# A change to a kernel

A Trainium2 kernel in raw Bass. Each change is traced through the code before it is run; then its result is given, and at the end why.

## The inputs

From the reference program:

~~~python
kernel_name = 'mk_cond_seq_d1_seqx_r2_a3c5b6'
~~~

The reference program's inputs, by name, type and shape:

~~~text
x: float32 [2, 2048, 576]
cond_1152: float32 [2, 576]
L0_cond_w_mod: float32 [576, 3456]
L0_cond_b_mod: float32 [3456]
L0_cond_w_qkv: float32 [576, 1728]
L0_cond_b_qkv: float32 [1728]
L0_cond_g_q: float32 [36]
L0_cond_g_k: float32 [36]
L0_cond_w_proj: float32 [576, 576]
L0_cond_b_proj: float32 [576]
L0_cond_w1: float32 [576, 2304]
L0_cond_b1: float32 [2304]
L0_cond_w2: float32 [2304, 576]
L0_cond_b2: float32 [576]
~~~

## The kernel

This version passes the check below. Parts that the changes do not touch are left out, as marked.

~~~python
import concourse.bass as bass
import numpy as np
from concourse import mybir
from collections import namedtuple
from contextlib import ExitStack
F32 = mybir.dt.float32
F32R = mybir.dt.float32r
F16 = mybir.dt.float16
BF16 = mybir.dt.bfloat16
I32 = mybir.dt.int32
ALU = mybir.AluOpType
ACT = mybir.ActivationFunctionType
AX = mybir.AxisListType
B, N, H = 2, 2048, 576
# ... lines 15 to 22 left out
CH = 512
TPC = CH // P
NCH = N // CH
NT = N // P
# ... lines 27 to 35 left out
SP = 112
# ... lines 37 to 39 left out
STEPS = NT // 2
UNITS = GH * NCH
LAG = 3
NP = 4
# ... lines 44 to 51 left out
class Start:
# ... lines 53 to 55 left out
    def __init__(self, nc, ctx, keep, place, ps, wq, xhi, x, c, w_mod, b_mod, w_qkv, b_qkv, g_q, g_k, b2, gates_dram):
        sb = lambda n, s, d, at: place("st_" + n, s, d, at)
        sem = lambda n: ctx.enter_context(nc.semaphore("st_" + n))
# ... lines 59 to 87 left out
        self.blank, self.mean_ready, self.centred, self.high, self.low = sem("blank"), sem("mean"), sem("centred"), sem("high"), sem("low")
        self.ones_ready, self.stk_ready = sem("ones"), sem("stk_ready")
        self.w_loaded, self.w_sum, self.w_mean, self.w_centred, self.w_high, self.w_low = (
            sem("w_" + n) for n in ("loaded", "sum", "mean", "centred", "high", "low"))
# ... lines 92 to 106 left out
    def load_tail(self, sp):
        w = self.w_mod[:, 2 * H:6 * H]
        sp.dma_start(self.wm_mid[:, :], w[3 * P:4 * P, :]).then_inc(self.wm_loaded[1][1], 16)
        sp.wait_ge(self.low, 1)
# ... lines 111 to 131 left out
    def load_words(self, sp, n):
        g = self.AHEAD + n
        tail, bias = self.of_group(self.w_qkv[KF * P:H, :], g), self.of_group(bcast(self.b_qkv, 0, KT), g)
        part = lambda i, p0, p1: self.word[n][i][p0:p1, :].rearrange("p (t n) -> p t n", t=3)
        for k in range(KF):
            sp.dma_start(part(k, 0, P), self.of_group(self.w_qkv[k * P:(k + 1) * P, :], g)).then_inc(self.w_loaded, 16)
        for p0, i, src in ((0, KF, tail), (KT, KF, tail), (0, KC, tail), (KT, KC, bias)):
            sp.dma_start(part(i, p0, p0 + KT), src).then_inc(self.w_loaded, 16)
# ... lines 140 to 165 left out
    def rows_of(self, pe, s):
        nc, vecs = self.nc, (2, 4)[s]
        tiles = ([self.wm_first[:, k, :] for k in range(KC)],
                 [self.wm_low[:, k, :] for k in range(3)] + [self.wm_mid[:, :], self.wm_tail[:, :]])[s]
        for k in range(KC):
# ... lines 171 to 175 left out
            for bank, c0, c1 in ((6, 0, 512), (7, 512, H)):
                for q in range(vecs):
                    last = nc.tensor.matmul(self.ps[32 * q:32 * q + 32, bank, 0:c1 - c0], self.sT[0:rows, k, :],
                                            tiles[k][0:rows, q * H + c0:q * H + c1], start=(k == 0), stop=(k == KC - 1))
# ... lines 180 to 211 left out
        whole = self.stage[g][:, :, 0:2 * GW].rearrange("p k (e d) -> p k e d", d=HD)
# ... lines 213 to 217 left out
    def cut_high(self, act, g):
        st, cols = self.stage[g], self.group_cols(g)
        act.wait_ge(self.centred, g + 1)
        act.activation(self.wq[:, 0:KF, cols], st[:, 0:KF, :], ACT.Copy, scale=WS).then_inc(self.high, 1)
    def cut_high_tail(self, act, g):
        st, cols = self.stage[g], self.group_cols(g)
        if g:
            act.wait_ge(self.low, g)
# ... lines 226 to 229 left out
        act.activation(self.bias_hi[96:97], st[96:97, KC, :], ACT.Copy, scale=WS).then_inc(self.high, 1)
    def lower(self, out, src, hi):
        return self.nc.vector.scalar_tensor_tensor(out=out, in0=src, scalar=WS, in1=hi, op0=ALU.mult, op1=ALU.subtract)
    def cut_low(self, dve, g):
        st, cols, wq = self.stage[g], self.group_cols(g), self.wq
        dve.wait_ge(self.high, 2 * g + 1)
        self.lower(wq[:, KF:2 * KF, cols], st[:, 0:KF, :], wq[:, 0:KF, cols])
    def cut_low_tail(self, dve, g):
        st, cols, wq = self.stage[g], self.group_cols(g), self.wq
        dve.wait_ge(self.high, 2 * g + 2)
        self.lower(wq[KT:P, 8, cols], st[KT:P, KF, :], self.tails[KT:P])
        self.lower(wq[96:97, 9, cols], st[96:97, KC, :], self.bias_hi[96:97]).then_inc(self.low, 1)
# ... lines 242 to 265 left out
            last = act.activation(self.word_hi[n][96:97], word[96:97], ACT.Copy, scale=WS)
        last.then_inc(self.w_high, 1)
    def low_word(self, dve, n, i):
        cols, word, wq = self.group_cols(self.AHEAD + n), self.word[n][i], self.wq
        dve.wait_ge(self.w_high, n * self.SLICED + i + 1)
        if i < KF:
            last = self.lower(wq[:, KF + i, cols], word, wq[:, i, cols])
        elif i == KF:
            last = self.lower(wq[KT:P, 8, cols], word[KT:P], self.word_hi[n][KT:P])
        else:
            last = self.lower(wq[96:97, 9, cols], word[96:97], self.word_hi[n][96:97])
        last.then_inc(self.w_low, 1)
def split_products(xhi, xlo, w, tokens, cols, bias=True):
    for k in range(KF):
        yield xhi[:, k, tokens], w[:, k, cols]
        yield xhi[:, k, tokens], w[:, KF + k, cols]
        yield xlo[:, k, tokens], w[:, k, cols]
    yield xhi[:, KF, tokens], w[:, 8, cols]
    if bias:
        yield xlo[0:97, KF, tokens], w[0:97, 9, cols]
    else:
        yield xlo[:, KF, tokens], w[:, 8, cols]
def attention_mlp(nc, keep, place, x, c, w_mod, b_mod, w_qkv, b_qkv, g_q, g_k, b2, sums_dram, den_dram, rden_dram, y_dram, out, halves,
                  w_proj, b_proj, w1, b1, w2, gates_dram):
    with ExitStack() as ctx:
        sem = lambda n: ctx.enter_context(nc.semaphore("at_" + n))
        xf = x.rearrange("b n h -> (b n) h")
# ... lines 293 to 300 stand in the diff
        xlo = sb("xlo", [P, KC, N], F16, 55040)
        qk_even = sb("qk_even", [P, QK, N], F16, 75520)
        v32 = sb("v32", [P, 2 * NT, GH, HD], F32, 108288)
        qk_odd = sb("qk_odd", [P, QK, N], F16, 126720)
        stk = sb("stk", [P, 2, TPC, QK, P], F16, 126720)
        sq = sb("sq", [P, TPC, 2 * GW], F32, 143104)
        xc = sb("xc", [P, 2, TPC, QK, HD], F32, 147712)
        p = sb("p", [P, NP, 2 * CH], F32, 159488)
        plo = sb("plo", [P, NP, 2 * CH], F32R, 175872)
        xin = sb("xin", [P, 2 * TPC, H], F32, 159488)
        y = sb("y", [P, TPC, KC * P], F32, 177920)
        aff = sb("aff", [P, 2, CH], F32, 188160)
        v16 = sb("v16", [P, 2, NT, VP], F16, 192256)
        vr = sb("vr", [P, 2, NT, RP], F32R, 196992)
        oT = sb("oT", [VW, CH], F32, 201856)
        tstk = sb("tstk", [P, QK, P], F16, 203904)
        txc = sb("txc", [P, QK, HD], F32, 205952)
        xy = sb("xy", [P, KC * P], F32, 207104)
        nmv = sb("nmv", [P, NT, 2], F32, 209664)
        nrstd = sb("nrstd", [P, 2, NT], F32, 209792)
        tssq = sb("tssq", [P, 2, QK], F32, 209920)
        diag = sb("diag", [P, P], F16, 209984)
        nmax = sb("nmax", [P, 1], F32, 210240)
        mv = sb("mv", [P, TPC, 2], F32, 210272)
        rstd = sb("rstd", [P, 2, TPC], F32, 210304)
        ssq = sb("ssq", [P, 2, 2, TPC * QK], F32, 210336)
        stats = sb("stats", [P, TPC, 2, 6], F32, 210848)
# ... lines 328 to 338 left out
        qkv_ready, raw_ready = sem("qkv"), sem("raw")
        sq_ready, ssq_ready, msq_ready, hrstd_ready = sem("sq"), sem("ssq"), sem("msq"), sem("hrstd")
        yn_ready, yg_ready, high_ready, low_ready = sem("yn"), sem("yg"), sem("high"), sem("low")
        tq_stored = [sem(f"tq_stored{n}") for n in range(len(STORED))]
        scores_ready, exp_done, plo_ready, pv_done = sem("scores"), sem("exp"), sem("plo"), sem("pv")
        oT_ready, oT_stored = sem("oT"), sem("oT_stored")
        t_mm, t_sq, t_ssq, t_msq, t_rstd, t_yn, t_yg, t_high, t_low, t_stored = (
            sem("t_" + n) for n in ("mm", "sq", "ssq", "msq", "rstd", "yn", "yg", "high", "low", "stored"))
        n_loaded, n_stats, n_mv, n_var, n_rstd, n_y, n_whole, n_stored = (
            sem("n_" + n) for n in ("loaded", "stats", "mv", "var", "rstd", "y", "whole", "stored"))
# ... lines 349 to 364 left out
        def _(sp):
            def load_x(t):
                if t >= 2:
                    sp.wait_ge(y_ready, t - 1)
                sp.dma_start(xin[:, (t % 2) * TPC:(t % 2 + 1) * TPC, :],
                             xf[t * CH:(t + 1) * CH, :].rearrange("(i p) n -> p i n", p=P)).then_inc(x_loaded[t % 2], 16)
            def turn_heads(m):
                t, i0, i1, _, n = PARTS[m]
                sp.wait_ge(low_ready, m + 1)
                sp.wait_ge(high_ready, 2 * m + 2)
                for i in range(i0, i1):
                    sp.dma_start_transpose(qk_even[:, :, (t * TPC + i) * P:(t * TPC + i + 1) * P],
                                           stk[:, t % 2, i, :, :].rearrange("p e n -> p (e n)")).then_inc(tq_stored[n], 16)
            start.load_c(sp)
            load_x(0)
            start.load_group(sp, 0)
            start.load_first(sp)
            load_x(1)
            start.load_group(sp, 1)
            load_x(2)
            start.load_low(sp)
            load_x(3)
            start.load_tail(sp)
            start.load_b2(sp, y_ready)
            sp.wait_ge(start.rows_ready, 2)
            turn_heads(0)
            turn_heads(1)
            start.store_gates(sp)
# ... lines 393 to 401 stand in the diff
                sp.wait_ge(oT_ready, U + 1 + OT)
                sp.wait_ge(oT_stored, OS * (U + OT))
                for part, p0 in ((0, 0), (1, RW)):
                    sp.dma_start(sums_dram[part, bass.ds(C, 1), bass.ds(h * HD, HD), :].rearrange("c d t -> (c d) t"),
                                 oT[p0:p0 + HD, :]).then_inc(oT_stored, 16)
                sp.dma_start(den_dram[bass.ds(C, 1), bass.ds(h, 1), :].rearrange("c h t -> (c h) t"),
                             oT[HD:RW, :]).then_inc(oT_stored, 16)
            def load_row(r):
                sp.wait_ge(n_mv, r + 1)
                sp.dma_start(xy[:, 0:H], xf[N + r * P:N + r * P + P, :]).then_inc(n_loaded, 16)
            def unit(G, u):
                U = G * UNITS + u
                if G == STATS_IN and u >= UNITS // 2:
                    load_row(2 * u - UNITS)
                if G == Y_IN:
                    if u == 0:
                        sp.wait_ge(n_mv, NT + 1)
                    sp.wait_ge(n_stored, 16 * u + 16)
                    sp.dma_start(xy[:, 0:H], xf[bass.ds(N + u * P, P), :]).then_inc(n_loaded, 16)
                if G == HATS_IN:
                    if u == 0:
                        sp.wait_ge(n_stored, 16 * NT + 16)
                    sp.wait_ge(n_lo, u + 1)
                    sp.dma_start(xy[:, :], y_dram[bass.ds(u * P, P), :]).then_inc(ny_loaded, 16)
                i = U - SLICED * UNITS
                if 0 <= i < SLICES:
                    src = slices[i][0]
                    if i == 0:
                        sp.wait_ge(n_lo, NT + 1)
                    else:
                        sp.wait_ge(w_low, i)
                    sp.dma_start(xy[0:src.shape[0], 0:H], src).then_inc(w_loaded, 16)
                if G == 1 and u == 0:
                    sp.wait_ge(scores_ready, UNITS * STEPS)
                    sp.wait_ge(start.w_loaded, 16 * 8)
                    start.load_words(sp, 1)
                if G < GROUPS - 1:
                    sp.wait_ge(t_low, U + 2)
# ... lines 440 to 445 stand in the diff
                    load_row(2 * u - UNITS + 1)
                if 0 <= i < SLICES:
                    src, half, r0, cols = slices[i]
                    n = src.shape[0]
                    sp.wait_ge(w_low, i + 1)
                    for h, part in enumerate((word_hi, word_lo)):
                        sp.dma_start(half[h, r0:r0 + n, cols].rearrange("p (a n) -> p a n", a=2), part[0:n]).then_inc(w_stored, 16)
                if G == GROUPS - 1:
                    if u == 0:
                        sp.wait_ge(w_stored, 32 * SLICES + 32)
                    rest.sync_early(sp, u)
                if G == Y_IN:
                    sp.wait_ge(n_whole, u + 1)
                    sp.dma_start(y_dram[bass.ds(u * P, P), :], xy[:, :]).then_inc(n_stored, 16)
            for G in range(GROUPS):
                for u in range(UNITS):
                    unit(G, u)
            store_sums(GROUPS - 1, UNITS - 1)
            sp.wait_ge(oT_stored, OS * (GROUPS * UNITS + OT))
            rest.sync(sp)
        @block.gpsimd
        def _(pool):
            gate = lambda n: pool.tensor_tensor(pgate[:, n:n + 1], keep.eps[:, 0:1], keep.eps[:, 0:1], ALU.add)
            def head(Hh):
                part, h = (Hh // GH) % 2, Hh % GH
                v = v32[:, part * NT:(part + 1) * NT, h, :]
                pool.wait_ge(pv_done, max(Hh - 1, 0) * NCH * STEPS + 1)
# ... lines 473 to 478 left out
            def head_of(n, t0, t1):
                v, tiles = v32[:, t0:t1, 0, :], slice(t0, t1)
                pool.wait_ge(raw_ready, RAWS if t1 == NT else 2 * t1 // TPC)
                gate(2)
                pool.tensor_copy(vr[:, 0, tiles, 0:HD], v)
                pool.tensor_copy(v16[:, 0, tiles, 0:HD], v).then_inc(first_head, 1)
                pool.wait_ge(first_head, 2 * n + 1)
                gate(1)
                pool.tensor_tensor(v16[:, 0, tiles, RW:VW], v, v16[:, 0, tiles, 0:HD], ALU.subtract).then_inc(first_head, 1)
            def tile_power(X):
# ... lines 489 to 491 left out
                pool.tensor_tensor(tssq[:, 1, :], tssq[:, 1, :], keep.power[:, 0:QK], ALU.pow).then_inc(t_rstd, 1)
            def rstd_of(t):
# ... lines 494 to 496 left out
                pool.tensor_tensor(rstd[:, 1, :], rstd[:, 0, :], keep.power[:, 0:TPC], ALU.pow).then_inc(rstd_ready, 1)
            def power(m):
                t, i0, i1 = PARTS[m][0:3]
                cols = slice(i0 * QK, i1 * QK)
                pool.wait_ge(ssq_ready, m + 1)
                pool.tensor_tensor(ssq[:, t % 2, 1, cols], ssq[:, t % 2, 0, cols], keep.head_eps[:, cols], ALU.add).then_inc(msq_ready, 1)
                pool.wait_ge(msq_ready, m + 1)
                pool.tensor_tensor(ssq[:, t % 2, 1, cols], ssq[:, t % 2, 1, cols], keep.power[:, cols], ALU.pow).then_inc(hrstd_ready, 1)
            pool.memset(keep.ident[:, :], 0.0).then_inc(start.ident_zero, 1)
            pool.memset(keep.ident16[:, :], 0.0).then_inc(start.ident_zero, 1)
            pool.memset(keep.power[:, :], -0.5)
            pool.memset(keep.eps[:, :], EPS)
            pool.memset(keep.head_eps[:, :], HD * EPS * WS * WS)
            pool.memset(keep.ones16[:, :], 1.0).then_inc(start.ident_zero, 1)
            pool.wait_ge(start.ident_zero, 3)
            for m in (keep.ident, keep.ident16):
                last = pool.affine_select(out=m[:, :], in_=m[:, :], compare_op=ALU.not_equal, fill=1.0,
                                          base=0, pattern=[[-1, P]], channel_multiplier=1)
            last.then_inc(start.ident_done, 1)
            rstd_of(0)
            for k in range(KC):
                pool.wait_ge(aff_ready, k + 1)
                pool.tensor_copy(xhi[:, k, 0:CH], aff[:, k % 2, :]).then_inc(xhi_ready, 1)
            rstd_of(1)
            rstd_of(2)
            power(0)
            pool.wait_ge(start.low, 2)
            pool.memset(v16[:, :, :, HD:HD + 1], 1.0)
            pool.memset(vr[:, :, :, HD:HD + 1].bitcast(F32), 1.0).then_inc(start.ones_ready, 1)
            rstd_of(3)
            pool.wait_ge(start.rows_ready, 2)
            for a in range(2):
# ... lines 529 to 540 stand in the diff
                if U == Y_IN * UNITS:
                    pool.wait_ge(n_mv, NT + 1)
                    pool.tensor_tensor(nrstd[:, 0, :], nmv[:, :, 1], keep.eps[:, 0:1].broadcast_to([P, NT]), ALU.add).then_inc(n_var, 1)
                    pool.wait_ge(n_var, 1)
                    pool.tensor_tensor(nrstd[:, 1, :], nrstd[:, 0, :], keep.power[:, 0:NT], ALU.pow).then_inc(n_rstd, 1)
                if U + 1 < TILES:
                    tile_power(U + 1)
                if start.slice_at(G, u):
                    start.centre_word(pool, *start.slice_at(G, u))
                if G == GROUPS - 1:
                    rest.gpsimd_early(pool, u)
                if u % NCH == 2 and U // NCH + 1 < B * NH:
                    head(U // NCH + 1)
            rest.gpsimd(pool)
        @block.scalar
        def _(act):
            def tile_high(X):
                act.wait_ge(t_yg, X + 1)
                act.wait_ge(t_stored, 16 * X + 16)
                act.copy(tstk[:, :, 1:1 + HD], txc[:, :, :]).then_inc(t_high, 1)
            def tile_high_again():
                act.copy(tstk[:, 0:GH, 1 + 2 * HD:SW], txc[:, 0:GH, :])
                act.copy(tstk[:, GH:QK, 1 + HD:1 + 2 * HD], txc[:, GH:QK, :]).then_inc(t_high, 1)
            def tile_v(X, row, bank=tile_bank):
                act.wait_ge(t_mm, X + 1)
                act.activation(v32[:, bass.ds(row, 1), :, :].rearrange("p a h d -> p (a h d)"), bank[:, 2 * GW:3 * GW],
                               ACT.Copy, scale=1.0 / WS)
# ... lines 568 to 588 left out
            def unit(G, u, sliced=False):
# ... lines 590 to 592 left out
                X = U + 1
                tail, fresh = G < GROUPS - 1, G < GROUPS - 2 or (G == GROUPS - 2 and not at_end)
                row = (G % 2) * NT if at_end else ((G + 1) % 2) * NT + u + 1
# ... lines 596 to 608 left out
                    if tail and s == (2 if first else 1):
                        tile_high_again()
                    if fresh and s == 2:
                        tile_v(X, row, second_bank if first else tile_bank)
                    if fresh and s == 3:
                        tile_square(X, second_bank if first else tile_bank)
                    if G == HATS_IN and s == 5:
                        hats(u, range(KF))
                    if G == HATS_IN and s == 7:
                        hats(u, (KF,))
                        hats_high(u)
                    if sliced and s == 5:
                        word_high(U - SLICED * UNITS)
                    if s == 5 and start.slice_at(G, u, 1):
                        start.high_word(act, *start.slice_at(G, u, 1))
                    if G == GROUPS - 1:
                        rest.scalar_early(act, u, s)
            def affine(t, k):
                n = t * KC + k
                if n == 0:
                    act.wait_ge(start.cols_ready, 1)
                act.wait_ge(xt_ready, n + 1)
                if n >= 2:
                    act.wait_ge(xlo_ready, n - 1)
                act.activation(aff[:, n % 2, :], ps[:, 4 + n % 2, :], ACT.Identity,
                               bias=keep.cols[:, 0, 0, k:k + 1], scale=keep.cols[:, 0, 1, k:k + 1]).then_inc(aff_ready, 1)
                if t:
# ... lines 636 to 642 stand in the diff
                    act.wait_ge(high_ready, 2 * t - 2)
                act.copy(xc[:, t % 2, i0:i1, :, :].rearrange("p i e d -> p i (e d)"), ps[:, i0:i1, 0:2 * GW])
                act.activation(v32[:, t * TPC + i0:t * TPC + i1, :, :].rearrange("p i h d -> p i (h d)"),
                               ps[:, i0:i1, 2 * GW:3 * GW], ACT.Copy, scale=1.0 / WS).then_inc(raw_ready, 1)
            def square(m):
                t, i0, i1, raws, _ = PARTS[m]
                act.wait_ge(raw_ready, raws)
                if m:
                    act.wait_ge(ssq_ready, m)
                act.activation(sq[:, i0:i1, :], xc[:, t % 2, i0:i1, :, :].rearrange("p i e d -> p i (e d)"), ACT.Square).then_inc(sq_ready, 1)
            def high(m):
                t, i0, i1 = PARTS[m][0:3]
                if m == 0:
                    act.wait_ge(start.stk_ready, 2)
                if t >= 2:
                    act.wait_ge(tq_stored[t - 2], 16 * TPC)
                act.wait_ge(yg_ready, m + 1)
                part, heads = stk[:, t % 2, i0:i1, :, :], xc[:, t % 2, i0:i1, :, :]
                act.copy(part[:, :, :, 1:1 + HD], heads).then_inc(high_ready, 1)
                act.copy(part[:, :, 0:GH, 1 + 2 * HD:SW], heads[:, :, 0:GH, :])
                act.copy(part[:, :, GH:QK, 1 + HD:1 + 2 * HD], heads[:, :, GH:QK, :]).then_inc(high_ready, 1)
            act.dma_start(start.gain2[:, 0, :], bcast(g_q, 0, P)).then_inc(start.small_loaded, 16)
            act.dma_start(start.gain2[:, 1, :], bcast(g_k, 0, P)).then_inc(start.small_loaded, 16)
            act.wait_ge(start.zeroed, 1)
            act.wait_ge(start.c_loaded, 16 * 2 * B)
            act.activation(start.eT[:, :, :], start.cT[:, :, :], ACT.Exp, scale=-1.0).then_inc(start.exp_ready, 1)
            start.cut_high(act, 0)
            start.cut_high_tail(act, 0)
            start.take_rows(act, 0)
# ... lines 672 to 680 stand in the diff
            raw(1)
            square(0)
            start.cut_high(act, 1)
            start.cut_high_tail(act, 1)
            affine(2, 0)
            affine(2, 1)
            raw(2)
            affine(2, 2)
            affine(2, 3)
            affine(2, 4)
            raw(3)
            square(1)
            start.take_rows(act, 1)
            start.scale_gates(act, y_ready)
            high(0)
            affine(3, 0)
            affine(3, 1)
            raw(4)
            affine(3, 2)
            affine(3, 3)
            start.take_cols(act, 1)
            square(2)
            affine(3, 4)
            raw(5)
            square(3)
# ... lines 706 to 722 stand in the diff
                sliced = min(max(SLICES - (G - SLICED) * UNITS, 0), UNITS) if G >= SLICED else 0
                if G == GROUPS - 1:
                    for u in range(UNITS - 1):
                        unit(G, u)
                elif G < 2:
                    for u in range(0 if G else 1, start.SLICED + 2):
                        unit(G, u)
                    with act.Fori(start.SLICED + 2, UNITS - 1) as u:
                        unit(G, u)
                elif sliced in (0, UNITS):
                    with act.Fori(0, UNITS - 1) as u:
                        unit(G, u, sliced > 0)
                else:
                    with act.Fori(0, sliced) as u:
                        unit(G, u, True)
                    with act.Fori(sliced, UNITS - 1) as u:
                        unit(G, u)
                unit(G, UNITS - 1, sliced == UNITS)
            keep_oT(GROUPS * UNITS)
            rest.scalar(act)
        @block.vector
        def _(dve):
            def tile_sum(X):
                dve.wait_ge(t_sq, X + 1)
                nc.vector.tensor_reduce(tssq[:, 0, :], txc[:, :, :], AX.X, ALU.add).then_inc(t_ssq, 1)
            def tile_normal(X, bank=tile_bank):
                dve.wait_ge(t_rstd, X + 1)
                nc.vector.scalar_tensor_tensor(out=txc[:, :, :], in0=bank[:, 0:2 * GW].rearrange("p (e d) -> p e d", e=QK), scalar=HD ** 0.5,
                                               in1=bcast(tssq[:, 1, :], 2, HD), op0=ALU.mult, op1=ALU.mult).then_inc(t_yn, 1)
                dve.wait_ge(t_yn, X + 2)
                nc.vector.tensor_tensor(txc[:, 0:GH, :], txc[:, 0:GH, :], bcast(keep.gain[:, :], 1, GH), ALU.mult).then_inc(t_yg, 1)
# ... lines 754 to 768 left out
            def unit(G, u, sliced=False):
# ... lines 770 to 772 left out
                X = U + 1
                tail, fresh = G < GROUPS - 1, G < GROUPS - 2 or (G == GROUPS - 2 and not at_end)
                for s in range(STEPS):
                    n = U * STEPS + s
                    dve.wait_ge(exp_done, n + 3)
                    high = p[:, s % NP, :].bitcast(BF16).rearrange("p (n t) -> p n t", t=2)[:, :, 1]
                    nc.vector.tensor_tensor(plo[:, s % NP, :], p[:, s % NP, :], high, ALU.subtract).then_inc(plo_ready, 1)
# ... lines 780 to 785 left out
                    if fresh and s == 3:
                        tile_sum(X)
                    if fresh and s == 6:
                        tile_normal(X, second_bank if first else tile_bank)
# ... lines 790 to 798 left out
                    if G == Y_IN and s == 6:
                        if isinstance(u, int) and u == 0:
                            dve.wait_ge(n_rstd, 1)
                        dve.wait_ge(n_loaded, 16 * (NT + u + 1))
# ... lines 803 to 856 left out
            def sum_of(m):
                t, i0, i1 = PARTS[m][0:3]
                dve.wait_ge(sq_ready, m + 1)
                nc.vector.tensor_reduce(ssq[:, t % 2, 0, i0 * QK:i1 * QK], sq[:, i0:i1, :].rearrange("p i (e d) -> p i e d", e=QK), AX.X, ALU.add).then_inc(ssq_ready, 1)
            def normal(m):
                t, i0, i1 = PARTS[m][0:3]
                dve.wait_ge(hrstd_ready, m + 1)
                heads = xc[:, t % 2, i0:i1, :, :].rearrange("p i e d -> p (i e) d")
                nc.vector.scalar_tensor_tensor(out=heads, in0=heads, scalar=HD ** 0.5, in1=bcast(ssq[:, t % 2, 1, i0 * QK:i1 * QK], 2, HD),
                                               op0=ALU.mult, op1=ALU.mult).then_inc(yn_ready, 1)
                dve.wait_ge(yn_ready, m + 1)
                queries = xc[:, t % 2, i0:i1, 0:GH, :]
                nc.vector.tensor_tensor(queries, queries, bcast(bcast(keep.gain[:, :], 1, GH), 1, i1 - i0), ALU.mult).then_inc(yg_ready, 1)
            def low(m):
                t, i0, i1 = PARTS[m][0:3]
                part = stk[:, t % 2, i0:i1, :, :]
                dve.wait_ge(high_ready, 2 * m + 1)
                for e, at in ((0, 1 + HD), (GH, 1 + 2 * HD)):
                    last = nc.vector.tensor_tensor(part[:, :, e:e + GH, at:at + HD], xc[:, t % 2, i0:i1, e:e + GH, :],
                                                   part[:, :, e:e + GH, 1:1 + HD], ALU.subtract)
                last.then_inc(low_ready, 1)
# ... lines 878 to 892 left out
            low_x(1, 2)
            low_x(1, 3)
            low_x(1, 4)
            normalise(2)
            sum_of(0)
            stats_of(3)
            low_x(2, 0)
            low_x(2, 1)
            start.cut_low(dve, 1)
            start.cut_low_tail(dve, 1)
            low_x(2, 2)
            low_x(2, 3)
            low_x(2, 4)
            normalise(3)
            normal(0)
            sum_of(1)
            low(0)
            start.bias_gate(dve)
            low_x(3, 0)
            low_x(3, 1)
            low_x(3, 2)
            low_x(3, 3)
            sum_of(2)
            low_x(3, 4)
            normal(1)
            sum_of(3)
            normal(2)
# ... lines 920 to 939 stand in the diff
                        g, h, i = G * GH * NT + n, n // NT, n % NT
                        dve.wait_ge(g_scores, g + 1)
                        nc.vector.tensor_reduce(nmax[:, 0:1], ps[:, 0:NCH, :].rearrange("p a n -> p (a n)"), AX.X, ALU.max,
                                                negate=True).then_inc(g_max, 1)
                        dve.wait_ge(g_max, g + 2)
                        nc.vector.tensor_scalar(diag[:, :], keep.ident16[:, :], nmax[:, 0:1], None, ALU.mult).then_inc(g_diag, 1)
                        dve.wait_ge(g_row, g + 1)
                        nc.vector.tensor_copy(qkT[G % 2][0:1, bass.ds(h, 1), bass.ds(i * P, P)].rearrange("p a n -> p (a n)"),
                                              hat_bank[0:1, 0:P]).then_inc(g_done, 1)
                    dve.nop()
                sliced = min(max(SLICES - (G - SLICED) * UNITS, 0), UNITS) if G >= SLICED else 0
                if G in (STATS_IN, Y_IN, GROUPS - 1):
                    for u in range(UNITS - 1):
                        unit(G, u)
                elif sliced in (0, UNITS):
                    with dve.Fori(0, UNITS - 1) as u:
                        unit(G, u, sliced > 0)
                else:
                    with dve.Fori(0, sliced) as u:
                        unit(G, u, True)
                    with dve.Fori(sliced, UNITS - 1) as u:
                        unit(G, u)
                unit(G, UNITS - 1, sliced == UNITS)
            rest.vector(dve)
        @block.tensor
        def _(pe):
            def scores(G, U, h, qc, s):
# ... lines 967 to 972 left out
            def sums(U, h, s):
                pe.wait_ge(plo_ready, U * STEPS + s + 1)
                for a in range(2):
                    high = p[:, s % NP, a * CH:(a + 1) * CH].bitcast(BF16).rearrange("p (n t) -> p n t", t=2)[:, :, 1]
                    nc.tensor.matmul(acc[0:VW, bass.ds((U % 2) * CH, CH)],
                                     v16[:, h % 2, 2 * s + a, 0:VW], high,
# ... lines 979 to 984 left out
            def tile_products(X, t, G, some, bank=tile_bank):
                ops = list(split_products(xhi, xlo, wq, bass.ds(t * P, P), slice(None)))
                g = G % NG
                if some.start == 0:
                    if isinstance(t, int) and t == 0 and G in (1, 2, 3):
                        pe.wait_ge(*((start.low, 2) if G == 1 else (start.w_low, start.SLICED * (G - 1))))
# ... lines 991 to 997 left out
                                            start=(n == 0), stop=(n == len(ops) - 1))
                if some.stop == len(ops):
                    last.then_inc(t_mm, 1)
            def hat_turns(u, ks):
                pe.wait_ge(ny_loaded, 16 * u + 16)
                if KF in ks:
                    pe.wait_ge(n_aff, u * KC + KF)
                for k in ks:
                    last = nc.tensor.transpose(hat_bank[:, (k % KF) * P:(k % KF + 1) * P], xy[:, k * P:(k + 1) * P], keep.ident[:, :])
                last.then_inc(n_turned, 1)
            def turn(t, ks):
                for k in ks:
                    n = t * KC + k
                    if k == 0:
                        pe.wait_ge(y_ready, t + 1)
                    if n >= 2:
                        pe.wait_ge(aff_ready, n - 1)
                    for i in range(TPC):
                        last = nc.tensor.transpose(ps[:, 4 + n % 2, i * P:(i + 1) * P], y[:, i, k * P:(k + 1) * P], keep.ident[:, :])
                    last.then_inc(xt_ready, 1)
            def product(t, i):
                if t and i == 0:
                    pe.wait_ge(xlo_ready, (t + 1) * KC)
                if t and i % 2 == 0:
                    pe.wait_ge(raw_ready, 2 * t - 1 + i // 2)
                t0 = (t * TPC + i) * P
                ops = list(split_products(xhi, xlo, wq, slice(t0, t0 + P), slice(None)))
# ... lines 1025 to 1031 stand in the diff
                    nc.tensor.matmul(mm_bank(0)[:, 0:3 * GW], l[:, k, 0:P], r[:, 0:3 * GW], start=first, stop=last)
                for k in range(KF):
                    pe.wait_ge(xlo_ready, k + 1)
                    if k == 0:
                        pe.wait_ge(start.high, 1)
                    one(xhi, wq[:, k, :], k, first=(k == 0))
                    one(xlo, wq[:, k, :], k)
                pe.wait_ge(start.low, 1)
                for k in range(KF):
                    one(xhi, wq[:, KF + k, :], k)
                pe.wait_ge(xlo_ready, KC)
                one(xhi, wq[:, 8, :], KF)
                one(xlo[0:97], wq[0:97, 9, :], KF, last=True)
            pe.wait_ge(start.silu_ready, 1)
            start.rows_of(pe, 0)
            pe.wait_ge(start.ident_done, 1)
# ... lines 1048 to 1057 stand in the diff
            turn(2, (0, 1))
            product(1, 1)
            turn(2, (2, 3))
            product(1, 2)
            turn(2, (4,))
            product(1, 3)
            start.rows_of(pe, 1)
            product(2, 0)
            turn(3, (0, 1))
            product(2, 1)
            start.turn_rows(pe, 1)
            turn(3, (2, 3))
            product(2, 2)
            turn(3, (4,))
            product(2, 3)
            for i in range(TPC):
                product(3, i)
            pe.wait_ge(start.cols_ready, 2)
            tile_products(0, 0, 1, range(0, 14))
            tile_products(1, 1, 1, range(0, 14), second_bank)
            pe.wait_ge(start.gain_step, 4)
            pe_unsafe = pe.value_load(keep.unsafe[0:1, 0:1], min_val=0, max_val=1)
            def attend(G, h, qc):
                u = h * NCH + qc
                U = G * UNITS + u
                fixed = isinstance(qc, int)
                first, at_end = fixed and U == 0, fixed and u == UNITS - 1
                fresh = G < GROUPS - 2 or (G == GROUPS - 2 and not at_end)
                for s in range(STEPS):
                    if first and s == 0:
                        pe.wait_ge(raw_ready, RAWS)
                        pe.wait_ge(start.ones_ready, 1)
                    if first and (s in (0, 2) or s >= 4):
                        n = s // 2 if s < 4 else s - 2
                        pe.wait_ge(tq_stored[n], 16 * STORED[n])
                    if fixed and u == 0 and G and s == 0:
                        pe.wait_ge(t_stored, 16 * G * NT + 16)
# ... lines 1095 to 1113 left out
            for G in range(GROUPS):
                with pe.If(pe_unsafe > 0):
                    with pe.Fori(0, GH * NT) as n:
                        g, h, i = G * GH * NT + n, n // NT, n % NT
                        if G == 0:
                            pe.wait_ge(raw_ready, RAWS)
                            for stored, tiles in zip(tq_stored, STORED):
                                pe.wait_ge(stored, 16 * tiles)
                        else:
                            pe.wait_ge(t_stored, 16 * G * NT + 16)
                        if G == HATS_IN + 1:
                            pe.wait_ge(n_aff, NT * KC)
                        pe.wait_ge(exp_done, G * UNITS * STEPS + 2)
                        pe.wait_ge(g_max, g + 1)
                        for c in range(NCH):
# ... lines 1129 to 1134 left out
                    pe.wait_ge(g_done, (G + 1) * GH * NT)
                    pe.nop()
                if G == GROUPS - 1:
                    for u in range(UNITS):
                        attend(G, u // NCH, u % NCH)
                    continue
                for h in range(GH):
                    attend(G, h, 0)
                    with pe.Fori(1, NCH if h + 1 < GH else NCH - 1) as qc:
                        attend(G, h, qc)
                attend(G, GH - 1, NCH - 1)
# ... lines 1146 to 1158 left out
class Mlp:
    UNITS_DONE = B * NG * UNITS
    TILES = (B * NG - 1) * NT
    CHUNKS = B * NCH
# ... lines 1163 to 1172 left out
    def __init__(self, nc, ctx, keep, place, ps, ends, x, sums_dram, den_dram, rden_dram, out, halves, b1, gates_dram):
        sb = lambda n, s, d, at: place("ml_" + n, s, d, at)
        sem = lambda n: ctx.enter_context(nc.semaphore("ml_" + n))
# ... lines 1176 to 1202 left out
        self.held_loaded, self.x_loaded, self.stored = [sem("held_loaded0"), sem("held_loaded1")], sem("x_loaded"), sem("stored")
# ... lines 1204 to 1223 left out
    def den_half(self, t, b):
        return t[b * NCH:(b + 1) * NCH, :, :].rearrange("c h t -> (c h t)").rearrange("(p n) -> p n", p=P)
# ... lines 1226 to 1234 left out
    def credits(self):
        for n, (s_, credit) in enumerate(((self.stored, 16), (self.gelu_done, 2), (self.hlo_ready, 2), (self.xlo_ready, 1))):
# ... lines 1237 to 1250 left out
    def load_x(self, sp, J):
        sp.wait_ge(self.stored, 16 * J if J else 16)
# ... lines 1253 to 1304 left out
    def sync(self, sp):
        def store(J):
            sp.wait_ge(self.out_ready, TPC * (J + 1))
            sp.dma_start(self.outf[J * CH:(J + 1) * CH, :].rearrange("(i p) n -> p i n", p=P),
                         self.x1[:, (J % 2) * TPC:(J % 2 + 1) * TPC, :]).then_inc(self.stored, 16)
# ... lines 1310 to 1323 left out
        for i in range(TPC):
            sp.wait_ge(self.out_ready, TPC * last + i + 1)
            sp.dma_start(self.outf[last * CH + i * P:last * CH + (i + 1) * P, :], self.x1[:, (last % 2) * TPC + i, :]).then_inc(self.stored, 16)
        sp.wait_ge(self.stored, 16 * (self.CHUNKS + TPC))
    def gpsimd_early(self, pool, u):
# ... lines 1329 to 1335 left out
        if u in self.NORMAL_IN:
# ... lines 1337 to 1340 left out
            pool.tensor_tensor(self.rstd[:, 1, i:i + 1], self.rstd[:, 0, i:i + 1], self.keep.power[:, 0:1], ALU.pow).then_inc(self.first_rstd, 1)
    def gpsimd(self, pool):
        pool.wait_ge(self.gates_loaded, 16)
        for J in range(self.CHUNKS):
            if J:
# ... lines 1346 to 1348 left out
                pool.tensor_tensor(self.rstd[:, 1, :], self.rstd[:, 0, :], self.keep.power[:, 0:TPC], ALU.pow).then_inc(self.rstd_ready, 1)
            pool.wait_ge(self.y_ready, J + 1)
            for i in range(TPC):
                row = self.x1[:, (J % 2) * TPC + i, :]
                last = pool.tensor_tensor(row, row, self.gates[:, J // NCH, 2, :], ALU.add)
# ... lines 1354 to 1360 left out
    def affine(self, act, J, k):
# ... lines 1362 to 1364 left out
        col = lambda v: self.keep.cols[:, J // NCH, v, k:k + 1]
# ... lines 1366 to 1456 left out
    def vector(self, dve):
        nc, keep = self.nc, self.keep
        def residual(J, i, r, v, after):
            self.gate_part(dve, i, r, self.pair(i), J // NCH, v)
# ... lines 1461 to 1605 left out
class Keep:
    def __init__(self, ctx, nc):
# ... lines 1608 to 1610 left out
        self.power = sb("power", [P, TPC * QK], F32)
# ... lines 1612 to 1618 left out
def dit_block(nc, x, c, w_mod, b_mod, w_qkv, b_qkv, g_q, g_k, w_proj, b_proj, w1, b1, w2, b2, out, o_dram, gates_dram):
    sums_dram = nc.dram_tensor("head_sums", (2, B * NCH, H, CH), F32, kind="Internal").ap()
    den_dram = nc.dram_tensor("head_den", (B * NCH, NH, CH), F32, kind="Internal").ap()
    rden_dram = nc.dram_tensor("head_rden", (B * NCH, NH, CH), F32, kind="Internal").ap()
# ... lines 1623 to 1652 left out
~~~

## The check

Each version is built for the chip and then run in the instruction-level simulator with its race detector on. The run must end, and the outputs must be finite and agree with the reference within bounds. A version can fail by a data race, a semaphore race, a deadlock, NaN or inf, wrong values, a read of memory that it has not written, or a refusal by the build. The simulator fills memory that was never written with NaN and refuses most reads of bytes that still belong to an earlier tile.

## Change 1, to the kernel above

~~~diff
--- before.py
+++ after.py
@@ -293,8 +293,8 @@
         GROUPS = B * NG
         TILES = (GROUPS - 1) * NT
         STATS_IN, Y_IN, HATS_IN = NG - 4, NG - 3, NG - 2
-        PARTS = ((0, 0, 4, 2, 0), (1, 0, 4, 4, 1), (2, 0, 2, 5, 2), (2, 2, 4, 6, 3), (3, 0, 2, 7, 4), (3, 2, 3, 8, 5), (3, 3, 4, 9, 5))
-        RAWS, STORED = 9, (4, 4, 2, 2, 2, 2)
+        PARTS = ((0, 0, 4, 2, 0), (1, 0, 4, 4, 1), (2, 0, 2, 5, 2), (2, 2, 4, 6, 3), (3, 0, 1, 7, 4), (3, 1, 2, 8, 4), (3, 2, 3, 9, 5), (3, 3, 4, 10, 5))
+        RAWS, STORED = 10, (4, 4, 2, 2, 2, 2)
         sb = lambda n, s, d, at: place("at_" + n, s, d, at)
         wq = sb("wq", [P, 10, 3 * H], F16, 0)
         xhi = sb("xhi", [P, KC, N], F16, 34560)
@@ -393,9 +393,6 @@
             for m in range(2, len(PARTS)):
                 turn_heads(m)
             sp.wait_ge(start.gates_stored, 16 * 3 * B)
-            for stored, tiles in zip(tq_stored, STORED):
-                sp.wait_ge(stored, 16 * tiles)
-            start.load_words(sp, 0)
             def store_sums(G, u):
                 U = G * UNITS + u
                 C, h = (G // NG) * NCH + u % NCH, (G % NG) * GH + u // NCH
@@ -440,6 +437,10 @@
                     sp.wait_ge(t_high, 2 * U + 3)
                     sp.dma_start_transpose(qkT[(G + 1) % 2][:, :, bass.ds(u * P, P)],
                                            tstk[:, :, :].rearrange("p e n -> p (e n)")).then_inc(t_stored, 16)
+                if U == 0:
+                    for stored, tiles in zip(tq_stored, STORED):
+                        sp.wait_ge(stored, 16 * tiles)
+                    start.load_words(sp, 0)
                 if U:
                     store_sums((U - 1) // UNITS, (U - 1) % UNITS)
                 if G == STATS_IN and u >= UNITS // 2:
@@ -529,12 +530,11 @@
                 pool.memset(stk[:, a, :, 0:GH, 0:1], 0.0)
                 pool.memset(stk[:, a, :, GH:QK, 0:1], 1.0)
                 pool.memset(stk[:, a, :, :, SW:P], 0.0).then_inc(start.stk_ready, 1)
-            for m in range(1, 5):
+            power(1)
+            head_of(0, 0, NT // 2)
+            for m in range(2, len(PARTS)):
                 power(m)
-            power(5)
-            power(6)
             tile_power(0)
-            head_of(0, 0, NT // 2)
             head_of(1, NT // 2, NT)
             for U in range(GROUPS * UNITS):
                 G, u = U // UNITS, U % UNITS
@@ -636,7 +636,7 @@
                     act.wait_ge(aff_ready, n + 1)
                     act.copy(xhi[:, k, t * CH:(t + 1) * CH], aff[:, n % 2, :]).then_inc(xhi_ready, 1)
             def raw(n):
-                t, i0, i1 = (n // 2, 2 * (n % 2), 2 * (n % 2) + 2) if n < RAWS - 2 else (NCH - 1, n - RAWS + TPC, n - RAWS + TPC + 1)
+                t, i0, i1 = (n // 2, 2 * (n % 2), 2 * (n % 2) + 2) if n < RAWS - TPC else (NCH - 1, n - RAWS + TPC, n - RAWS + TPC + 1)
                 act.wait_ge(qkv_ready, n + 1)
                 if t >= 2 and i0 == 0:
                     act.wait_ge(low_ready, t - 1)
@@ -672,9 +672,9 @@
             start.take_cols(act, 0)
             for k in range(KC):
                 affine(0, k)
+            raw(0)
             affine(1, 0)
             affine(1, 1)
-            raw(0)
             affine(1, 2)
             affine(1, 3)
             affine(1, 4)
@@ -706,17 +706,20 @@
             high(1)
             raw(6)
             square(4)
-            high(2)
             raw(7)
             square(5)
+            high(2)
             raw(8)
             square(6)
             high(3)
+            raw(9)
+            square(7)
             high(4)
+            high(5)
             tile_v(0, NT)
             tile_square(0)
-            high(5)
             high(6)
+            high(7)
             for G in range(GROUPS):
                 if G == 0:
                     unit(0, 0)
@@ -920,20 +923,23 @@
             low(1)
             sum_of(4)
             normal(3)
+            sum_of(5)
             low(2)
-            sum_of(5)
             normal(4)
             sum_of(6)
             low(3)
             normal(5)
+            sum_of(7)
             low(4)
-            tile_sum(0)
             normal(6)
             low(5)
-            low(6)
-            tile_normal(0)
+            tile_sum(0)
             dve.wait_ge(start.gain_step, 4)
             dve_unsafe = dve.value_load(keep.unsafe[0:1, 0:1], min_val=0, max_val=1)
+            normal(7)
+            low(6)
+            low(7)
+            tile_normal(0)
             for G in range(GROUPS):
                 with dve.If(dve_unsafe > 0):
                     with dve.Fori(0, GH * NT) as n:
@@ -1025,7 +1031,7 @@
                 for n, (l, r) in enumerate(ops):
                     last = nc.tensor.matmul(mm_bank(i)[:, 0:3 * GW], l, r[:, 0:3 * GW],
                                             start=(n == 0), stop=(n == len(ops) - 1))
-                if i % 2 or (t, i) == (NCH - 1, TPC - 2):
+                if i % 2 or t == NCH - 1:
                     last.then_inc(qkv_ready, 1)
             def first_product():
                 def one(l, r, k, first=False, last=False):
@@ -1048,10 +1054,10 @@
             start.turn_rows(pe, 0)
             turn(0, range(KC))
             first_product()
+            product(0, 1)
             turn(1, (0, 1))
-            product(0, 1)
+            product(0, 2)
             turn(1, (2, 3))
-            product(0, 2)
             turn(1, (4,))
             product(0, 3)
             product(1, 0)
~~~

### Trace

1. The diff, in order.
- `PARTS` splits (3,0,2) into (3,0,1) and (3,1,2), giving 8 parts. `RAWS` becomes 10 and `STORED` is unchanged.
- SP: the six `tq_stored` waits and `load_words(sp, 0)` move from before the unit loop into unit U=0, after its `dma_start_transpose` into `qkT[1]`.
- Pool: `head_of(0, 0, NT // 2)` moves to after `power(1)`, and the power loop now runs to part 7.
- `raw`: the threshold becomes `RAWS - TPC`.
- ACT: `raw(0)` moves before `affine(1, 0)`. The tail is reordered, with `raw(9)`, `square(7)` and `high(7)` added.
- DVE: the tail is reordered. The `gain_step` wait and value load move ahead of `normal(7)`.
- PE: `qkv_ready` is incremented for every tile of t=3. `product(0, 1)` and `product(0, 2)` move one place earlier among the turns.

2. Counts. `qkv_ready` gets i=1 and i=3 for t=0..2, six in all, then four for t=3, which makes 10. `raw(n)` for n<6 gives t=n//2. n=6..9 gives t=3 and i0 = n-10+4 = 0,1,2,3. The `raws` entries 2,4,5,6,7,8,9,10 match: part 4 needs raw(6), which is count 7, and part 7 needs raw(9), which is 10. Parts 4 and 5 put 2 tiles on `tq_stored[4]` (32), and parts 6 and 7 put 2 on `[5]`. `STORED` agrees.

3. Do products of t=3 overwrite PSUM banks that have not been read? `pe.wait_ge(raw_ready, 2 * t - 1 + i // 2)` gives 5 for i=0, so raw(4) has emptied banks 0 and 1. It gives 6 for i=2, so raw(5) has emptied banks 2 and 3. Odd tiles follow in program order. raw(6) reads one bank per tile while PE writes the next one. No overlap arises.

4. Does the ACT/DVE tail lock?
- raw(6) wants `low_ready` 2 and `high_ready` 4. ACT has done high(1), and DVE's low(1) needs only `high_ready` 3.
- square(4) wants `ssq_ready` 4, supplied by sum_of(3). square(5) wants 5: sum_of(4) follows low(1).
- DVE then runs normal(3), sum_of(5), low(2). low(2) wants `high_ready` 5, and high(2) follows square(5).
- square(6) wants `ssq_ready` 6, which sum_of(5) gives before low(2). sum_of(6) takes square(6).
- high(3) wants `yg_ready` 4 from normal(3). square(7) wants 7 from sum_of(6), and sum_of(7) takes square(7).
- high(4) and high(5) follow normal(4) and normal(5). tile_square(0) then feeds tile_sum(0), which stands after low(5).
- normal(7), high(6), high(7), low(6) and low(7) close the chain.
No cycle appears.

5. Pool. `head_of(0, 0, 8)` waits `raw_ready` 2*8/4 = 4. raw(0)..raw(3) cover tiles 0..7, and all four precede high(0) on ACT. Its ones column is guarded by the earlier `start.low` wait. `power(7)` waits `ssq_ready` 8 from sum_of(7), ahead of `tile_power(0)`. DVE's normals 1..7 get `hrstd_ready` in order, and tile_sum(0) does not need Pool. Progress holds.

6. The `raw(0)` move. It waits `qkv_ready` 1, from `product(0, 1)`, which PE now issues right after `first_product`. Those need xhi and xlo of chunk 0 and `start.low` 1. ACT's share (`cut_high(0)`, `affine(0, k)`) lies before `raw(0)`. Turns of chunk 1 wait `aff_ready` 4 at n=5, reached by then. The move is safe.

7. `gain_step` on DVE: its incrementers are in lines left out. The PE also waits for 4 before attending. Nothing printed after this point in the ACT or Pool tails names it, so no fault can be shown.

8. The moved SP waits. Which bytes does the U=0 transpose write? `qk_odd` stands at 126720 and `stk` at the same 126720. From the printed offsets, `sq` occupies 4608 bytes = 4*2*GW*4, so GW=144. `qk_odd` has 32768 bytes = QK*2048*2, so QK=8. The destination `qkT[1][:, :, 0:128]` covers 256 bytes at 126720 + 4096*e, assuming `qkT[1]` is `qk_odd`, since `stk` feeds `qk_even` for group 0.
- One (half, tile) of `stk` is 8*128*2 = 2048 bytes.
- e=2, offset 8192, is `stk[:, 1, 0, 0, :]`, source of part 4.
- e=3, offset 12288, is `stk[:, 1, 2, 0, :]`, source of part 6.
- e=0 and e=1 hit `stk[:, 0, 0]` and `stk[:, 0, 2]`, sources of parts 2 and 3.
- e=4..7 land in `sq` and `xc`.

9. Are the `sq` and `xc` bytes free? tile 0's low part on DVE comes after low(7), and its high part on ACT comes after high(7) and square(7). The SP waits on `t_low` and `t_high` therefore cover those readers. The transposing readers of `stk` are different: they are DMAs that SP issued in `turn_heads`, and only `tq_stored` reports their completion.

10. Does another wait carry that completion? Before the change, all six `tq_stored` waits stood before the unit loop. Now SP at U=0 waits `t_low` 2 and `t_high` 3. `t_high` 3 comes from `tile_high_again()` at s=2 of unit 0. `t_low` 2 must come no later than DVE's s=3, since `tile_sum(X)` there reads `txc` refilled with tile 1. These steps depend on exps, hence on scores of steps up to about 3. PE's `first and (s in (0, 2) or s >= 4)` waits `tq_stored[0]` at s=0 and `[1]` at s=2. It waits `[2]`, `[3]`, `[4]`, `[5]` only at s=4, 5, 6 and 7. ACT's `high` waits only `tq_stored[0]` and `[1]`. Hence nothing printed orders parts 2 to 7 before the new write. The PE branch that waits for all of them runs only when `pe_unsafe > 0`.

11. Does the shared SP queue order it? The Trainium skill's page on DMA bandwidth and descriptors states that nothing orders DMAs across the 16 engines, and that the completion semaphore is the ordering an author has. Within one engine, an earlier descriptor has finished reading when a later one completes, but a read of `stk` on one engine and a write of `qk_odd` on another have no such tie. This kernel guards the same pattern elsewhere: the reload of `xy` waits `n_stored` although both DMAs are on SP.

12. `load_words(sp, 0)` itself still follows all six waits, and its consumers only get it later. SP reaches it once tile 0 is turned, which does not need the words. No hang follows.

13. Weighing. The counts, PSUM banks and tail order close. The remaining fault is the U=0 transpose writing `qk_odd` over `stk` bytes whose transposing reads are not ordered before it. It is missing on every schedule as an ordering, though by timing the reads may have ended. The forecast is a data race in SBUF. The doubt is whether the detector treats DMAs of one queue as ordered.

Verdict before the run: it fails with a data race (chance of passing: 27 in 100).

### Result

The version failed with a data race.

~~~text
RaceCondition: Single-core race (core 0)
WRITE(at_qk_odd) without proper synchronization with prior op READ(at_stk) that updates at_tq_stored2 to 16, but this WRITE only waited on at_tq_stored2 >= 0. Both are SDMA packets (numbered per (queue, engine) ring, over the whole run, in the order their producers registered them): prior is packets on HWDGE queue of SP (qSPDynamicHW) engines 0,1,2,3,4,5,6,7,8,9,10,11,12,13,14,15 (#45 on engine 0); current is packets on HWDGE queue of SP (qSPDynamicHW) engines 0,1,2,3,4,5,6,7,8,9,10,11,12,13,14,15 (#53 on engine 0): the two DMAs spray these bytes over their engines differently (or the simulato [cut]
Prior Instruction I-110 :  SP DmaTransposeAnt wait:S[at_high]>=6 out=[dt.float16@at_qk_even_set+1024:[[16384, 128], [2048, 8], [1, 128]]] in=[dt.float16@at_stk_set:[[8192, 128], [1, 1024]]] tile_src_rows=16 tile_src_cols=128  update:S[at_tq_stored2]+=16
Current Instruction I-131 :  SP DmaTransposeAnt wait:S[at_t_high]>=3 out=[dt.float16@at_qk_odd_set:[[16384, 128], [2048, 8], [1, 128]]] in=[dt.float16@at_tstk_set:[[1024, 128], [1, 1024]]] tile_src_rows=16 tile_src_cols=128  update:S[at_t_stored]+=16
~~~

## Trying a fix

Steps 8 to 11 found this. I-110 is part 2's transpose, whose read of `at_stk` raises `at_tq_stored2`; I-131 is the U=0 write of `at_qk_odd`, waiting only on `at_t_high` 3. The message is cut after "simulato". The six waits must precede that write; `load_words(sp, 0)` can stay behind it.

~~~diff
--- before.py
+++ after.py
@@ -394,4 +394,6 @@
                 turn_heads(m)
             sp.wait_ge(start.gates_stored, 16 * 3 * B)
+            for stored, tiles in zip(tq_stored, STORED):
+                sp.wait_ge(stored, 16 * tiles)
             def store_sums(G, u):
                 U = G * UNITS + u
@@ -439,6 +441,4 @@
                                            tstk[:, :, :].rearrange("p e n -> p (e n)")).then_inc(t_stored, 16)
                 if U == 0:
-                    for stored, tiles in zip(tq_stored, STORED):
-                        sp.wait_ge(stored, 16 * tiles)
                     start.load_words(sp, 0)
                 if U:
~~~

Full counts on all six `tq_stored` semaphores, 64, 64 and four times 32, now precede every write of `qkT[1]`, so parts 2 to 7 have finished reading `stk`. All eight `turn_heads` are issued earlier on SP, so these waits need nothing from the unit loop and add no cycle. `load_words(sp, 0)` still follows them. The remaining risk is a second fault in the reordered tails, or in the later word loads, whose buffers are in lines left out. Chance of passing: 84 in 100.

The patched version passed the check.

The pass confirms that the missing waits were the fault and that `load_words(sp, 0)` can stay at U=0; the patched version was not run on a chip. The patch cures it, giving up only the overlap of tile 0's turn with late `stk` reads. The wait for `at_t_high` 3 is the one printed with I-131; by the code SP had also waited for `t_low` 2 before it. The moved loop was the only repair tested, and its two hunks ran together.

## Why change 1 failed

The deciding rule is on the Trainium skill's page on DMA bandwidth and descriptors: nothing orders DMAs across the 16 engines, and only the full completion semaphore does. Before the change, the loop over `zip(tq_stored, STORED)` before the unit loop supplied it for every `stk` read. By that rule a chip is exposed too: a late `stk` read could take `qk_odd` bytes. How often was not run.

The trace in hindsight. Steps 8 to 11 decided it and hold. The result settles that `qkT[1]` is `qk_odd` and that QK is 8. It also settles step 13's doubt: sharing the SP queue was not enough here. Within one ring a later write does follow an earlier read, but nothing is ordered across engines. The message gives as one reading that the two DMAs spread these bytes over their engines differently; its other reading is cut off.

Step 7 could not be decided from the printed lines; the pass of the patched version shows that the earlier `gain_step` wait does not lock. Step 10's account of where `t_low` 2 and `t_high` 3 come from rests on left-out lines, since the initial credits are not printed; the message confirms the missing wait.

To carry over. When completion waits of DMAs are moved later, list every access that now comes before their new place, aliased tensors included. A write to bytes that those DMAs read or write, or a read of bytes that they write, needs some other ordering after them. Sharing the SP queue does not order two DMAs that spray the shared bytes over their engines differently.
